# Decoder layer with causal attention, time-warped context and product-key expert lookup

A Trainium2 kernel in raw Bass, and a series of changes to it. Each change is traced through the code, then its result is given.

The kernel runs three phases over 32 batches. The first phase computes attention and a normalised `x1`, and writes distances to the context rows into `dist_d`. In the second, DVE fills a time-warp table in four groups of 32 partitions and climbs back through it, PE folds the path, ACT copies the result into `bounds`, and a pipeline on Pool, PE, DVE, ACT and SP masks, warps, normalises and stores each batch. The third phase applies the product-key lookup. In the first two phases each engine runs its own stages through `pipeline`, which unrolls a peel and then loops, except that Pool's `masks` are fully unrolled in the second; stages of different engines are ordered by counting semaphores, and most pipelined buffers have two or four slots chosen by batch index.

## The inputs

The reference program's inputs, by name, type and shape:

~~~text
x: float32 [32, 256, 256]
ctx_1024: float32 [32, 77, 256]
L0_attn_qkv_w: float32 [48, 256]
L0_attn_qkv_b: float32 [48]
L0_attn_proj_w: float32 [256, 256]
L0_attn_proj_b: float32 [256]
L0_ffn_bn_gamma: float32 [256]
L0_ffn_bn_beta: float32 [256]
L0_ffn_w_q: float32 [2048, 256]
L0_ffn_keys_p: float32 [8, 64, 2, 128]
L0_ffn_down: float32 [16384, 256]
L0_ffn_up: float32 [16384, 256]
~~~

## The kernel

This version passes the check below. Parts that the changes do not touch are left out, as marked.

~~~python
from contextlib import ExitStack
import concourse.bass as bass
from concourse import mybir
F32 = mybir.dt.float32
I32 = mybir.dt.int32
U32 = mybir.dt.uint32
ALU = mybir.AluOpType
ACT = mybir.ActivationFunctionType
AX = mybir.AxisListType
P = 128
BIG = 1e30
TINY = 1e-30
EPS = 1e-5
def decoder_layer(nc, x, xT, ctx_rows_d, ctx_cols_d, wqkvT_d, bqkv_d, projT_d, projb_d, gamma_d, beta_d, wq_d,
                  keysT_d, table_d, out_d):
    NB, S2, C = ctx_rows_d.shape
    T = x.shape[0] // NB
    NT = T // P
    CC = C // P
    HS = wqkvT_d.shape[1] // 3
    NHEAD = C // HS
    TILES = x.shape[0] // P
    KD, NPH, NK = keysT_d.shape
    NH = NPH // 2
    K = 8
    NE, W2 = table_d.shape
    NG = 4
    RG = (S2 + NG - 1) // NG
    RP = NG * RG
    W = T + 1
    assert NB == P // NG and C == T == 2 * P and W2 == 2 * C and NK == 64 and KD == P and NH == 8
    ctx = ExitStack()
    with ctx:
        def sb(name, shape, dt=F32):
            return ctx.enter_context(nc.sbuf_tensor(name, shape, dt))
        def sem(name):
            return ctx.enter_context(nc.semaphore(name))
        x1_d = nc.dram_tensor("x1_scratch", (x.shape[0], C), F32, kind="Internal").ap()
        x2_d = nc.dram_tensor("x2_scratch", (x.shape[0], C), F32, kind="Internal").ap()
        dist_d = nc.dram_tensor("dist_scratch", (NB, RP * T), F32, kind="Internal").ap()
        bank = [ctx.enter_context(nc.psum_tensor(f"bank{i}", [P, 512], F32)) for i in range(8)]
        ident = sb("ident", [P, P])
        places = sb("places", [P, NK])
        GAP = 32
# ... lines 45 to 53 left out
        DN = NK * NK // P * C
# ... lines 55 to 89 left out
        root_ready = sem("root_ready")
        dist_out = [sem(f"dist_out{i}") for i in range(2)]
        cost_in = [sem(f"cost_in{g}") for g in range(NG)]
        table_init = sem("table_init")
        tables_done = sem("tables_done")
        steps_ready = sem("steps_ready")
        entry_done = sem("entry_done")
        jumps_done = sem("jumps_done")
        path_done = sem("path_done")
        bounds_mm = sem("bounds_mm")
        bounds_ready = sem("bounds_ready")
        x1_in = [sem(f"x1_in{i}") for i in range(2)]
        mask_ready = sem("mask_ready")
        warp_mm = sem("warp_mm")
        shift2_ready = sem("shift2_ready")
        rs2_done = sem("rs2_done")
        stats2_done = sem("stats2_done")
        var2_ready = sem("var2_ready")
        std2_ready = sem("std2_ready")
        x2_ready = sem("x2_ready")
        x2_out = [sem(f"x2_out{i}") for i in range(2)]
        x2T_mm = sem("x2T_mm")
        bn_done = sem("bn_done")
        bnvar_ready = sem("bnvar_ready")
        bnstd_ready = sem("bnstd_ready")
        norm_ready = sem("norm_ready")
        pool_rests, dve_rests, act_rests, pe_rests = sem("pool_rests"), sem("dve_rests"), sem("act_rests"), sem("pe_rests")
        x2_in = [sem(f"x2_in{i}") for i in range(2)]
        res_in = sem("res_in")
# ... lines 119 to 145 left out
        ctx_rows = early.enter_context(nc.sbuf_tensor("ctx_rows", [S2, NB, C], F32))
        ctx_norm = early.enter_context(nc.sbuf_tensor("ctx_norm", [RP, NB], F32))
        iota = early.enter_context(nc.sbuf_tensor("iota", [P, T], F32))
        iota_i = early.enter_context(nc.sbuf_tensor("iota_i", [P, T], I32))
        causal = early.enter_context(nc.sbuf_tensor("causal", [P, NT, P], F32))
        wqkv = early.enter_context(nc.sbuf_tensor("wqkv", [P, CC, 2 * GAP + HS], F32))
        bias = early.enter_context(nc.sbuf_tensor("bias", [2 * GAP + HS, 1], F32))
        proj = early.enter_context(nc.sbuf_tensor("proj", [P, C], F32))
        ones = early.enter_context(nc.sbuf_tensor("ones", [P, RP], F32))
        fold = early.enter_context(nc.sbuf_tensor("fold", [P, NB], F32))
        bn = early.enter_context(nc.sbuf_tensor("bn", [P, CC, NB, 6], F32))
        def loop(eng, start, end):
            return nc.Fori(start, end, engines=bass.OrderedEngineSet([eng.engine]), hint_back_edge=True)
        def rest(eng, spare):
            eng.sem_inc(spare, 1)
        def later(b, n):
            return not (isinstance(b, int) and b < n)
        def pipeline(eng, stages, peel, unroll=2, total=NB):
            def step(i, lane):
                for stage, lag, *lanes in stages:
                    if lag is None:
                        stage()
                        continue
                    b = i - lag
                    if not isinstance(b, int) or 0 <= b < total:
                        stage(b, (lane - lag) % (lanes[0] if lanes else 2))
            for i in range(peel):
                step(i, i)
            with loop(eng, 0, (total - peel) // unroll) as j:
                for u in range(unroll):
                    step(j * unroll + (peel + u), peel + u)
            for i in range(total, total + max(lag or 0 for _, lag, *_ in stages)):
                step(i, i)
        def dmas(b, par):
            return 8 * (b - par) + 16
        with ExitStack() as st:
            def sa(name, shape, dt=F32):
                return st.enter_context(nc.sbuf_tensor(name, shape, dt))
# ... lines 184 to 216 left out
            def _(sp):
                def one(ap, b):
                    return ap[bass.ds(b, 1)].rearrange("a p t c -> (a p) t c")
                def load_xT(b, par):
                    if isinstance(b, int) and b == 1:
                        sp.wait_ge(consts, 1)
                        for dst, src in ((projT[:, :], projT_d), (proj[HS:HS + 1, :], projb_d),
                                         (gamma[:, :], gamma_d), (beta[:, :], beta_d)):
                            sp.dma_start(dst, src).then_inc(p_in, 16)
                    if isinstance(b, int) and 2 <= b < 2 + NB // 8:
                        some = slice(8 * (b - 2), 8 * (b - 1))
                        sp.dma_start(ctx_rows[:, some, :], ctx_rows_d[some].rearrange("b s c -> s b c"))\
                            .then_inc(ctx_in[b - 2], 16)
                        sp.dma_start(ctx_cols[:, :, some, :],
                                     ctx_cols_d[:, some].rearrange("(k p) b s -> p k b s", k=CC))\
                            .then_inc(ctx_in[b - 2], 16)
                    if later(b, 2):
                        sp.wait_ge(qkv_mm, b - 1)
                    sp.dma_start(xT_sb[:, par], one(xTb, b)).then_inc(xT_in[par], 16)
                def load_x(b, par):
                    if later(b, 2):
                        sp.wait_ge(sum_done, b - 1)
                    sp.dma_start(x_sb[:, par], one(xb, b)).then_inc(x_in[par], 16)
                def store_x1(b, par):
                    sp.wait_ge(x1_ready, b + 1)
                    sp.dma_start(one(x1b, b), x1_sb[:, par]).then_inc(x1_out[par], 16)
                def store_dist(b, par):
                    sp.wait_ge(root_ready, b + 1)
                    sp.dma_start(dist_d[bass.ds(b, 1)].rearrange("a (i j) -> (a i) j", i=RP),
                                 dist_sb[:, par]).then_inc(dist_out[par], 16)
                for part in range(3):
                    of = slice(HS * part, HS * (part + 1))
                    at = slice(GAP * part, GAP * part + HS)
                    sp.dma_start(wqkv[:, :, at], wqkvT_d[:, of].rearrange("(k p) d -> p k d", k=CC)).then_inc(w_in, 16)
                    sp.dma_start(bias[at, :], bqkv_d[of]).then_inc(w_in, 16)
                pipeline(sp, [(load_xT, 0), (load_x, 5), (store_x1, 7), (store_dist, 10)], 12)
                for par in range(2):
                    sp.wait_ge(x1_out[par], 16 * NB // 2)
                    sp.wait_ge(dist_out[par], 16 * NB // 2)
            @block.gpsimd
            def _(pool):
                pool.memset(wqkv[:, :, HS:GAP], 0.0)
                pool.memset(wqkv[:, :, GAP + HS:2 * GAP], 0.0)
                pool.memset(ones[:, :], 1.0)
                pool.memset(qT[:, :, :], 0.0)
                pool.memset(kT[:, :, :], 0.0)
                pool.memset(vT[:, :, :], 0.0)
                pool.memset(v_sb[:, :, :, :], 0.0)
                pool.memset(proj[:, :], 0.0)
                pool.memset(headT[:, :, :], 1.0)
                pool.memset(ctxm2[:, :, :, :], 0.0)
                pool.memset(ctx_norm[:, :], 0.0)
                pool.memset(eps_col[:, :], EPS)
                pool.memset(ident[:, :], 0.0)
                pool.memset(causal[:, :, :], 1.0)
                pool.iota(iota_i[:, :], [[1, T]], base=0, channel_multiplier=0)
                pool.drain()
                pool.affine_select(out=ident[:, :], in_=ident[:, :], compare_op=ALU.not_equal, fill=1.0, base=0,
                                   pattern=[[-1, P]], channel_multiplier=1)
                pool.affine_select(out=causal[:, :, :], in_=causal[:, :, :], compare_op=ALU.is_ge, fill=0.0,
                                   base=0, pattern=[[0, NT], [1, P]], channel_multiplier=-1)
                pool.drain()
                pool.nop().then_inc(consts, 1)
                def squares(b, par):
                    pool.wait_ge(x1T_ready, b + 1)
                    pool.tensor_tensor(x1sq[:, :, :], x1T[:, par], x1T[:, par], ALU.mult)
                    pool.drain()
                    if later(b, 2):
                        pool.wait_ge(dist_mm, b - 1)
                    pool.tensor_tensor(x1sum[:, par, :], x1sq[:, 0, :], x1sq[:, 1, :], ALU.add).then_inc(sq_ready, 1)
                    pool.drain()
                pipeline(pool, [(squares, 0)], 2)
            @block.tensor
            def _(pe):
# ... lines 291 to 340 left out
                def dist(b, par):
# ... lines 342 to 347 left out
                    pe.wait_ge(sq_ready, b + 1)
                    pe.matmul(ps_dist, ones[:, :], x1sum[:, par, :], start=False, stop=True).then_inc(dist_mm, 1)
                pe.wait_ge(consts, 1)
                pe.wait_ge(w_in, 16 * 6)
                pipeline(pe, [(head, 2), (qkv, 0), (wei, 1), (turn_v, 1), (attn, 3), (turn_x1, 6), (dist, 7)], 10)
            @block.scalar
            def _(act):
                def qkv(b, par):
                    act.wait_ge(qkv_mm, b + 1)
                    if later(b, 2):
                        act.wait_ge(wei_mm, b - 1)
                    act.activation(qT[0:HS, par, :], ps_qkv[0:HS, :], ACT.Identity, bias=bias[0:HS, :])
                    act.activation(kT[0:HS, par, :], ps_qkv[GAP:GAP + HS, :], ACT.Identity, bias=bias[GAP:GAP + HS, :])\
                        .then_inc(qk_ready, 1)
                    if later(b, 2):
                        act.wait_ge(v_mm, b - 1)
                    act.activation(vT[0:HS, par, :], ps_qkv[2 * GAP:, :], ACT.Identity, bias=bias[2 * GAP:, :])\
                        .then_inc(vT_ready, 1)
                def wei_off(b, par):
                    act.wait_ge(weid_ready, b + 1)
                    act.wait_ge(wei_mm, b + 1)
                    if later(b, 2):
                        act.wait_ge(head_mm, b - 1)
                    act.activation(weiT[:, par, 2, :], ps_wei[:, 2, :], ACT.Copy).then_inc(weio_ready, 1)
                def x1_cols(b, par):
                    act.wait_ge(x1T_mm, b + 1)
                    if later(b, 2):
                        act.wait_ge(dist_mm, b - 1)
                        act.wait_ge(sq_ready, b - 1)
                    act.activation(x1T[:, par], ps_x1T[:, :, :], ACT.Copy).then_inc(x1T_ready, 1)
                def ctx_scale(b, par):
                    if not later(b, 1):
                        for part in ctx_in:
                            act.wait_ge(part, 32)
                    if later(b, 2):
                        act.wait_ge(dist_mm, b - 1)
                    rest(act, act_rests)
                    act.activation(ctxm2[:, par, :, 0:S2],
                                   ctx_cols[:, :, bass.ds(b, 1), :].rearrange("p k a s -> p k (a s)"),
                                   ACT.Copy, scale=-2.0).then_inc(ctxm2_ready, 1)
                def head(b, par):
                    act.wait_ge(head_mm, b + 1)
                    if later(b, 2):
                        act.wait_ge(attn_mm, b - 1)
                    act.activation(headT[0:HS, par, :], ps_head[0:HS], ACT.Copy).then_inc(head_ready, 1)
                def std(b, par):
                    act.wait_ge(var_ready, b + 1)
                    act.activation(sd1[:, par, :], mv1[:, par, :, 1], ACT.Sqrt, bias=eps_col[:, :])\
                        .then_inc(std_ready, 1)
                def root(b, par):
                    act.wait_ge(dist_ready, b + 1)
                    act.activation(dist_sb[:, par, :], dist_sb[:, par, :], ACT.Sqrt).then_inc(root_ready, 1)
                act.wait_ge(consts, 1)
                act.wait_ge(w_in, 16 * 6)
                pipeline(act, [(root, 9), (head, 2), (qkv, 0), (wei_off, 1), (ctx_scale, 6), (x1_cols, 6), (std, 4)], 12)
            @block.vector
            def _(dve):
                def v(b, par):
                    dve.wait_ge(v_mm, b + 1)
                    if later(b, 2):
                        dve.wait_ge(head_mm, b - 1)
                    dve.tensor_copy(v_sb[:, par, :, 0:HS], ps_v[:, :, 0:HS]).then_inc(v_ready, 1)
                def wei_diag(b, par):
                    dve.wait_ge(wei_mm, b + 1)
                    if later(b, 2):
                        dve.wait_ge(head_mm, b - 1)
                    dve.tensor_tensor(weiT[:, par, 0:2, :], ps_wei[:, 0:2, :], causal[:, :, :], ALU.mult)\
                        .then_inc(weid_ready, 1)
                def dist(b, par):
                    dve.wait_ge(dist_mm, b + 1)
                    if later(b, 2):
                        dve.wait_ge(dist_out[par], dmas(b, par) - 16)
                    dve.tensor_scalar(dist_sb[:, par, :], ps_dist, ctx_norm[:, bass.ds(b, 1)], TINY, ALU.add, ALU.max)\
                        .then_inc(dist_ready, 1)
                def residual(b, par):
                    dve.wait_ge(attn_mm, b + 1)
                    dve.wait_ge(x_in[par], dmas(b, par))
                    dve.tensor_tensor(y1[:, par], ps_attn, x_sb[:, par], ALU.add).then_inc(sum_done, 1)
                def recip(b, par):
                    dve.wait_ge(std_ready, b + 1)
                    dve.reciprocal(rs1[:, par, :], sd1[:, par, :])
                def settle():
                    dve.drain()
                def stats(b, par):
                    for t in range(NT):
                        dve.bn_stats(out=st1[:, par, t, :], in_=y1[:, par, t, :])
                def aggr(b, par):
                    for t in range(NT):
                        last = dve.bn_aggr(out=mv1[:, par, t, :], in_=st1[:, par, t, :])
                    last.then_inc(var_ready, 1)
                def scale(b, par):
                    if later(b, 2):
                        dve.wait_ge(x1_out[par], dmas(b, par) - 16)
                        dve.wait_ge(x1T_mm, b - 1)
                    for t in range(NT):
                        last = dve.tensor_scalar(x1_sb[:, par, t, :], y1[:, par, t, :], mv1[:, par, t, 0:1],
                                                 rs1[:, par, t:t + 1], ALU.subtract, ALU.mult)
                    last.then_inc(x1_ready, 1)
                def norms(b, par):
                    if isinstance(b, int) and b < NB // 8:
                        dve.wait_ge(ctx_in[b], 32)
                        for k in range(8 * b, 8 * b + 8):
                            dve.tensor_tensor_reduce(out=sq_scr[:, k % 8, :], in0=ctx_rows[:, k, :],
                                                     in1=ctx_rows[:, k, :], scale=1.0, scalar=0.0, op0=ALU.mult,
                                                     op1=ALU.add, accum_out=ctx_norm[0:S2, k:k + 1])
                def setup(b, par):
                    if not later(b, 1):
                        dve.wait_ge(p_in, 64)
                        dve.tensor_reduce(proj[0:HS, :], projT[:, :].rearrange("d (c h) -> d c h", h=NHEAD), AX.X,
                                          ALU.add).then_inc(setup_v, 1)
                        dve.tensor_copy(iota[:, :], iota_i[:, :])
                        dve.tensor_copy(places[:, :], iota_i[:, 0:NK])
                        dve.tensor_reduce(fold[:, :], ident[:, :].rearrange("p (g b) -> p b g", g=NG), AX.X, ALU.add)
                dve.wait_ge(consts, 1)
                pipeline(dve, [(residual, 4), (recip, 5), (dist, 8), (wei_diag, 1), (v, 1), (setup, 1), (settle, None),
                               (norms, 4), (stats, 4), (scale, 5), (settle, None), (aggr, 4)], 10)
        with ExitStack() as st:
            def sw(name, shape, dt=F32):
                return st.enter_context(nc.sbuf_tensor(name, shape, dt))
            cost = shared[:, 0 * RG * T:1 * RG * T]
            acc = sw("acc", [P, (RG + 1) * W])
            best = sw("best", [P, RG * T])
            is_left = shared[:, 1 * RG * T:2 * RG * T]
            entry = shared[:, 2 * RG * T:3 * RG * T]
            picked = sw("picked", [P, 2, T])
            path = sw("path", [P, RG + 1])
            steps = sw("steps", [P, T])
            lo_hi = sw("lo_hi", [P, 2, RP])
            bounds = sw("bounds", [RP, 2, NB])
            wq_rows = sw("wq_rows", [P, NPH, C])
            keysT = sw("keysT", [P, NPH, NK])
            below = sw("below", [S2, 2, T])
            mask = sw("mask", [S2, 2, T])
            x1_sb = sw("x1_again", [P, 2, NT, C])
            st2 = sw("st2", [P, 2, NT, 6])
            mv2 = sw("mv2", [P, 2, NT, 2])
            sd2 = sw("sd2", [P, 2, NT])
            rs2 = sw("rs2", [P, 2, NT])
            nb2 = sw("nb2", [P, 2, NT])
            x2_sb = sw("x2_sb", [P, 2, NT, C])
            ps_bounds = bank[0][0:RP, 0:2 * NB].rearrange("p (a b) -> p a b", a=2)
            ps_warp = [bank[i][:, :].rearrange("p (t c) -> p t c", t=NT) for i in (1, 2, 5, 6)]
            ps_x2T = [bank[3 + i][:, :].rearrange("p (c t) -> p c t", c=CC) for i in range(2)]
            ps_key = [bank[4 + i] for i in range(4)]
            x1b = x1_d.rearrange("(b t p) c -> b p t c", b=NB, t=NT)
            x2b = x2_d.rearrange("(b t p) c -> b p t c", b=NB, t=NT)
            acc3 = acc[:, :].rearrange("p (r w) -> p r w", w=W)
            best3 = best[:, :].rearrange("p (r t) -> p r t", t=T)
            left3 = is_left[:, :].rearrange("p (r t) -> p r t", t=T)
            entry3 = entry[:, :].rearrange("p (r t) -> p r t", t=T)
            SCALE = 2.0 * T
            MID, END = RG // 2, 3 * RG // 4
            ps_dn = [bank[5 + i][:, :].rearrange("p (k c e) -> p k c e", k=CC, c=2) for i in range(2)]
            by_parity = table_d[0:NK * NK].rearrange("(h j b) w -> b h j w", b=2, j=NK // 2)
            block = st.enter_context(nc.Block())
            @block.sync
            def _(sp):
                for g in range(NG):
                    sp.dma_start(cost[NB * g:NB * (g + 1), :], dist_d[:, RG * T * g:RG * T * (g + 1)])\
                        .then_inc(cost_in[g], 16)
                sp.dma_start(keysT[:, :, :], keysT_d).then_inc(wq_in, 16)
                sp.dma_start(wq_rows[:, :, :], wq_d.rearrange("(g d) c -> d g c", g=NPH)).then_inc(wq_in, 16)
                def one(ap, b):
                    return ap[bass.ds(b, 1)].rearrange("a p t c -> (a p) t c")
                def load(b, par):
                    if later(b, 2):
                        sp.wait_ge(warp_mm, b - 1)
                    sp.dma_start(x1_sb[:, par], one(x1b, b)).then_inc(x1_in[par], 16)
                def store(b, par):
                    sp.wait_ge(x2_ready, b + 1)
                    sp.dma_start(one(x2b, b), x2_sb[:, par]).then_inc(x2_out[par], 16)
                sp.wait_ge(tables_done, 1)
                sp.wait_ge(jumps_done, 1)
                for i in range(4):
                    some = slice(8 * i, 8 * (i + 1))
                    for b in range(2):
                        sp.dma_start(dn[P // 2 * b:P // 2 * (b + 1), some, :], by_parity[b][:, some, 0:C])\
                            .then_inc(dn_in[i], 16)
                pipeline(sp, [(load, 0), (store, 3)], 6)
                for par in range(2):
                    sp.wait_ge(x2_out[par], 16 * NB // 2)
                for n in range(2):
                    sp.dma_start(x2_tile[:, n], x2_d[n * 2 * P:(n + 1) * 2 * P].rearrange("(a p) c -> p a c", a=2))\
                        .then_inc(x2_in[n], 16)
            @block.gpsimd
            def _(pool):
                pool.memset(acc3[:, :, 0:1], BIG)
                pool.memset(acc[0:NB, 1:W], BIG)
                pool.drain()
                pool.memset(acc[0:NB, 0:1], 0.0)
                pool.drain()
                short = S2 - RG * (NG - 1)
                pool.memset(acc3[P - NB:P, short + 1:, 1:W], BIG)
                pool.memset(best[P - NB:P, short * T:], BIG)
                pool.drain()
                pool.memset(lo_hi[:, :, :], 0.0)
                pool.memset(path[:, :], 0.0)
                pool.drain()
                pool.nop().then_inc(table_init, 1)
                pool.wait_ge(entry_done, 1)
                pool.tensor_copy(best3[:, MID:END, 0:1], entry3[:, MID:END, 0:1])
                pool.tensor_tensor(best3[:, MID:END, 1:T], entry3[:, MID:END, 1:T], entry3[:, MID:END, 0:T - 1], ALU.subtract)
                pool.drain()
                pool.nop().then_inc(jumps_done, 1)
                pool.wait_ge(bounds_ready, 1)
                def masks(b, par):
                    if later(b, 2):
                        pool.wait_ge(warp_mm, b - 1)
                    pool.tensor_scalar(mask[:, par, :], iota[0:S2, :], bounds[0:S2, 0, b:b + 1], None, ALU.is_ge)
                    pool.tensor_scalar(below[:, par, :], iota[0:S2, :], bounds[0:S2, 1, b:b + 1], None, ALU.is_le)
                    pool.drain()
                    pool.tensor_tensor(mask[:, par, :], mask[:, par, :], below[:, par, :], ALU.mult).then_inc(mask_ready, 1)
                for b in range(NB):
                    masks(b, b % 2)
            @block.scalar
            def _(act):
                act.activation(steps[:, :], iota[:, :], ACT.Copy, scale=1.0 / SCALE).then_inc(steps_ready, 1)
                act.wait_ge(keymap_mm, 1)
                for i in range(4):
                    kc = act.activation(keymap[:, i // 2, (i % 2) * 512:(i % 2 + 1) * 512], ps_key[i][:, :], ACT.Copy)
                kc.then_inc(keymap_done, 1)
                for q in range(NK // 4):
                    act.wait_ge(dnT_mm, q + 1)
                    act.activation(dnT[:, :, 2 * q:2 * q + 2, :], ps_dn[q % 2], ACT.Copy).then_inc(dnT_ready, 1)
                act.wait_ge(bounds_mm, 1)
                act.activation(bounds[:, :, :], ps_bounds[:, :, :], ACT.Copy, scale=SCALE).then_inc(bounds_ready, 1)
                def std(b, par):
                    act.wait_ge(var2_ready, b + 1)
                    act.activation(sd2[:, par, :], mv2[:, par, :, 1], ACT.Sqrt, bias=eps_col[:, :])\
                        .then_inc(std2_ready, 1)
                def norm(b, lane):
                    par = lane % 2
                    act.wait_ge(shift2_ready, b + 1)
                    if later(b, 2):
                        act.wait_ge(x2_out[par], dmas(b, par) - 16)
                        act.wait_ge(x2T_mm, b - 1)
                    for t in range(NT):
                        last = act.activation(x2_sb[:, par, t, :], ps_warp[lane][:, t, :], ACT.Identity,
                                              scale=rs2[:, par, t:t + 1], bias=nb2[:, par, t:t + 1])
                    last.then_inc(x2_ready, 1)
                pipeline(act, [(norm, 4, 4), (std, 3)], 8, unroll=4)
                act.wait_ge(bnvar_ready, 1)
                act.activation(bn_tmp[:, :], bn_mv[:, :, 1], ACT.Sqrt, bias=eps_col[:, :]).then_inc(bnstd_ready, 1)
            @block.tensor
            def _(pe):
                pe.wait_ge(wq_in, 32)
                for c in range(CC):
                    for g in range(NPH):
                        mm = pe.matmul(ps_key[2 * c + g // NH][:, (g % NH) * NK:(g % NH + 1) * NK],
                                       wq_rows[:, g, c * P:(c + 1) * P], keysT[:, g, :], start=True, stop=True)
                mm.then_inc(keymap_mm, 1)
                pe.wait_ge(keymap_done, 1)
                for q in range(NK // 4):
                    if q % 4 == 0:
                        pe.wait_ge(dn_in[q // 4], 32)
                    if q >= 2:
                        pe.wait_ge(dnT_ready, q - 1)
                    for k in range(CC):
                        for c in range(2):
                            mm = pe.transpose(ps_dn[q % 2][:, k, c, :], dn[:, 2 * q + c, k * P:(k + 1) * P], ident[:, :])
                    mm.then_inc(dnT_mm, 1)
                pe.wait_ge(path_done, 1)
                for a in range(2):
                    mm = pe.matmul(ps_bounds[:, a, :], lo_hi[:, a, :], fold[:, :], start=True, stop=True)
                mm.then_inc(bounds_mm, 1)
                def warp(b, lane):
                    par = lane % 2
                    pe.wait_ge(mask_ready, b + 1)
                    pe.wait_ge(x1_in[par], dmas(b, par))
                    if later(b, 4):
                        pe.wait_ge(x2_ready, b - 3)
                    for t in range(NT):
                        pe.matmul(ps_warp[lane][:, t, :], mask[:, par, t * P:(t + 1) * P],
                                  ctx_rows[:, bass.ds(b, 1), :].rearrange("s a c -> s (a c)"),
                                  start=True, stop=False)
                        mm = pe.matmul(ps_warp[lane][:, t, :], ident[:, :], x1_sb[:, par, t, :], start=False, stop=True)
                    mm.then_inc(warp_mm, 1)
                def turn(b, par):
                    pe.wait_ge(x2_ready, b + 1)
                    if later(b, 2):
                        pe.wait_ge(bn_done, b - 1)
                    for c in range(CC):
                        for t in range(NT):
                            mm = pe.transpose(ps_x2T[par][:, c, t * P:(t + 1) * P],
                                              x2_sb[:, par, t, c * P:(c + 1) * P], ident[:, :])
                    mm.then_inc(x2T_mm, 1)
                pipeline(pe, [(turn, 4), (warp, 1, 4)], 8, unroll=4)
            @block.vector
            def _(dve):
                dve.wait_ge(table_init, 1)
                for g in range(NG):
                    q = slice(NB * g, NB * (g + 1))
                    rows = min(RG, S2 - RG * g)
                    dve.wait_ge(cost_in[g], 16)
                    if g:
                        dve.tensor_copy(acc[q, 0:W], acc[NB * (g - 1):NB * g, RG * W:(RG + 1) * W])
                        dve.drain()
                    def row(w, t):
                        dve.tensor_tensor(best[q, bass.ds(t, T)], acc[q, bass.ds(w + 1, T)], acc[q, bass.ds(w, T)],
                                          ALU.min)
                        dve.drain()
                        dve.tensor_tensor_scan(acc[q, bass.ds(w + W + 1, T)], best[q, bass.ds(t, T)],
                                               cost[q, bass.ds(t, T)], BIG, ALU.min, ALU.add)
                        dve.drain()
                    for r in range(rows):
                        row(r * W, r * T)
                dve.tensor_tensor(left3, acc3[:, 1:, 0:T], best3, ALU.is_ge)
                dve.tensor_tensor(entry3, acc3[:, 0:RG, 0:T], acc3[:, 0:RG, 1:W], ALU.is_le)
                dve.wait_ge(steps_ready, 1)
                dve.drain()
                dve.scalar_tensor_tensor(out=best3, in0=entry3, scalar=-0.75 / SCALE,
                                         in1=steps[:, None, :].to_broadcast([P, RG, T]), op0=ALU.mult, op1=ALU.add)
                dve.drain()
                for lo, hi in ((MID, RG), (0, MID)):
                    rows = slice(lo * T, hi * T)
                    dve.tensor_tensor_scan(entry[:, rows], is_left[:, rows], best[:, rows], 0.0, ALU.add, ALU.min)
                    dve.drain()
                    dve.nop().then_inc(entry_done, 1)
                for lo, hi in ((END, RG), (0, MID)):
                    dve.tensor_copy(best3[:, lo:hi, 0:1], entry3[:, lo:hi, 0:1])
                    last = dve.tensor_tensor(best3[:, lo:hi, 1:T], entry3[:, lo:hi, 1:T], entry3[:, lo:hi, 0:T - 1],
# ... lines 669 to 671 left out
                def climb(q, r, t, par):
                    dve.scalar_tensor_tensor(out=picked[q, par, :], in0=steps[q, :], scalar=path[q, bass.ds(r + 1, 1)],
                                             in1=best[q, bass.ds(t, T)], op0=ALU.is_le, op1=ALU.mult,
                                             accum_out=path[q, bass.ds(r, 1)])
                    dve.drain()
                for g in range(NG - 1, -1, -1):
                    q, rows = slice(NB * g, NB * (g + 1)), min(RG, S2 - RG * g)
                    if g == NG - 1:
                        dve.memset(path[q, rows:rows + 1], (T - 1) / SCALE)
                    else:
                        dve.tensor_copy(path[q, RG:RG + 1], path[NB * (g + 1):NB * (g + 2), 0:1])
                    dve.drain()
                    for r in range(rows - 1, -1, -1):
                        climb(q, r, r * T, r % 2)
                for g in range(NG):
                    q, rows = slice(NB * g, NB * (g + 1)), min(RG, S2 - RG * g)
                    for a in range(2):
                        dve.tensor_copy(lo_hi[q, a, RG * g:RG * g + rows], path[q, a:a + rows])
                dve.drain()
                dve.nop().then_inc(path_done, 1)
                def stats(b, lane):
                    dve.wait_ge(warp_mm, b + 1)
                    for t in range(NT):
                        last = dve.bn_stats(out=st2[:, lane % 2, t, :], in_=ps_warp[lane][:, t, :])
                    last.then_inc(stats2_done, 1)
                def aggr(b, par):
                    dve.wait_ge(stats2_done, b + 1)
                    rest(dve, dve_rests)
                    for t in range(NT):
                        last = dve.bn_aggr(out=mv2[:, par, t, :], in_=st2[:, par, t, :])
                    last.then_inc(var2_ready, 1)
                def recip(b, par):
                    dve.wait_ge(std2_ready, b + 1)
                    dve.reciprocal(rs2[:, par, :], sd2[:, par, :]).then_inc(rs2_done, 1)
                def shift(b, par):
                    dve.wait_ge(rs2_done, b + 1)
                    rest(dve, dve_rests)
                    dve.scalar_tensor_tensor(out=nb2[:, par, :], in0=mv2[:, par, :, 0], scalar=-1.0,
                                             in1=rs2[:, par, :], op0=ALU.mult, op1=ALU.mult)\
                        .then_inc(shift2_ready, 1)
                def chan_stats(b, par):
                    dve.wait_ge(x2T_mm, b + 1)
                    for c in range(CC):
                        last = dve.bn_stats(out=bn[:, c, bass.ds(b, 1), :].rearrange("p a s -> p (a s)"),
                                            in_=ps_x2T[par][:, c, :])
                    last.then_inc(bn_done, 1)
                pipeline(dve, [(recip, 3), (stats, 2, 4), (shift, 3), (chan_stats, 5), (aggr, 2)], 8, unroll=4)
                dve.drain()
                for c in range(CC):
                    last = dve.bn_aggr(out=bn_mv[:, c, :], in_=bn[:, c, :, :].rearrange("p b s -> p (b s)"))
                last.then_inc(bnvar_ready, 1)
                dve.wait_ge(bnstd_ready, 1)
                dve.reciprocal(bn_scale[:, :], bn_tmp[:, :])
                dve.drain()
                dve.tensor_tensor(bn_scale[:, :], bn_scale[:, :], gamma[:, :], ALU.mult)
                dve.drain()
                dve.tensor_tensor(bn_tmp[:, :], bn_mv[:, :, 0], bn_scale[:, :], ALU.mult)
                dve.drain()
                dve.tensor_tensor(bn_shift[:, :], beta[:, :], bn_tmp[:, :], ALU.subtract).then_inc(norm_ready, 1)
        early.close()
        with ExitStack() as st:
            def se(name, shape, dt=F32):
                return st.enter_context(nc.sbuf_tensor(name, shape, dt))
            HK = NH * K
            GROUPS = TILES // 2
            H2 = P // 2
            NQ = 16
            TQ = P // NQ
            NA = NQ // 2
            LQ = NK // NQ
            SLOTS = 4
# ... lines 743 to 783 left out
            def half(i):
                return slice(H2 * i, H2 * (i + 1))
            def scores_of(g, a):
                if isinstance(g, int) and g < 2 and g != a:
                    return ps_score01 if a else ps_score10
                return ps_score[0] if isinstance(g, int) and g == 1 else ps_score[a]
            def vals_of(g):
                return ps_vals0 if isinstance(g, int) and g == 0 else ps_vals
            def within(g, n):
                return not isinstance(g, int) or g + n < GROUPS
            block = st.enter_context(nc.Block())
            @block.sync
            def _(sp):
                def one(ap, g):
                    return ap[bass.ds(g, 1)].rearrange("g p a c -> (g p) a c")
                def store(g):
                    sp.wait_ge(y_ready, g + 1)
                    sp.dma_start(one(outg, g), yo[:, :, :]).then_inc(y_out, 16)
                def load_res(g):
                    if later(g, 1):
                        sp.wait_ge(y_out, 16 * g)
                    sp.dma_start(yo[:, :, :], one(resg, g)).then_inc(res_in, 16)
                def load_tile(g, par):
                    sp.wait_ge(xT_mm, g - 1)
                    sp.dma_start(x2_tile[:, par], one(x2g, g)).then_inc(x2_in[par], 16)
                for c in range(2):
                    sp.dma_start(up[half(c), :, :], rows_d[:, :, C:2 * C]).then_inc(up_in, 16)
                load_res(0)
                def step(g, par):
                    if within(g, 2):
                        load_tile(g + 2, par)
                    if later(g, 1):
                        store(g - 1)
                        load_res(g)
                groups(sp, step)
                store(GROUPS - 1)
                sp.wait_ge(y_out, 16 * GROUPS)
            @block.gpsimd
            def _(pool):
                def gated(g, par, q):
                    pool.wait_ge(hot_ready, g * NQ + (q + 1))
                    rest(pool, pool_rests)
                    lo = hot[:, q % SLOTS, 1]
                    pool.tensor_tensor(lo, lo, valsT[:, par, 2, TQ * q:TQ * (q + 1), None].to_broadcast([P, TQ, NK]),
                                       ALU.mult).then_inc(gated_ready, 1)
                def step(g, par):
                    for q in range(NQ):
                        gated(g, par, q)
                groups(pool, step)
            @block.tensor
            def _(pe):
                def turn(g, par):
                    pe.wait_ge(x2_in[par], 8 * (g - par) + 16)
                    if later(g, 1):
# ... lines 838 to 959 left out
            def _(act):
# ... lines 961 to 969 left out
                def raw_in(g, par):
# ... lines 971 to 973 left out
                    act.activation(x2T[:, par].rearrange("p k c m -> p k m c"),
                                   ps_xT.rearrange("p k (m c) -> p k m c", c=2), ACT.Copy).then_inc(x2T_ready, 1)
                def gates(g, a):
                    act.wait_ge(sel_ready, 2 * g + (a + 1))
# ... lines 978 to 982 left out
                def vals_cols(g, par):
                    act.wait_ge(valsT_mm, g + 1)
                    rest(act, act_rests)
                    act.activation(valsT[:, par], vals_of(g), ACT.Copy).then_inc(valsT_ready, 1)
                def gelu(g, par, q):
                    act.wait_ge(h_mm, g * NQ + (q + 1))
                    rest(act, act_rests)
                    act.activation(gelh[par][:, LQ * q:LQ * (q + 1), :], ps_h[q % 2], ACT.Gelu).then_inc(gel_ready, 1)
                def std(g):
                    act.wait_ge(var3_ready, g + 1)
                    rest(act, act_rests)
                    act.activation(sd3[:, :], mv3[:, :, 1], ACT.Sqrt, bias=eps_col[:, :]).then_inc(std3_ready, 1)
                act.wait_ge(norm_ready, 1)
                norm_in(0)
# ... lines 997 to 1028 left out
            def _(dve):
# ... lines 1030 to 1083 left out
                def coefs(g, par, n):
# ... lines 1085 to 1091 left out
                    last.then_inc(coef_ready, 1)
                def norm(g):
                    dve.wait_ge(out_mm, g + 1)
                    dve.wait_ge(res_in, 16 * (g + 1))
# ... lines 1096 to 1104 left out
                    last.then_inc(var3_ready, 1)
                def scale(g):
                    dve.wait_ge(std3_ready, g + 1)
                    dve.reciprocal(rs3[:, :], sd3[:, :])
# ... lines 1109 to 1137 left out
def kernel(x, ctx_1024, L0_attn_qkv_w, L0_attn_qkv_b, L0_attn_proj_w, L0_attn_proj_b, L0_ffn_bn_gamma,
# ... lines 1139 to 1143 left out
    B, T, C = x.shape
# ... lines 1145 to 1166 left out
    for name, v in ins.items():
        arrays[f"in_{name}"] = v
        args.append(nc.dram_tensor(f"in_{name}", v.shape, mybir.dt.from_np(v.dtype), kind="ExternalInput").ap())
    args.append(nc.dram_tensor("out_y", (B * T, C), mybir.dt.float32, kind="ExternalOutput").ap())
# ... lines 1171 to 1174 left out
~~~

## The check

Each version is built for the chip and then run in the instruction-level simulator with its race detector on. The run must end, and the outputs must be finite and agree with the reference within bounds. A version can fail by a data race (a PSUM bank conflict among them), a semaphore race, a deadlock, NaN or inf, wrong values, a read of memory that it has not written, or a refusal by the build. The simulator fills memory that was never written with NaN and refuses most reads of bytes that still belong to an earlier tile.

## Change 1, to the kernel above

~~~diff
--- before.py
+++ after.py
@@ -477,7 +477,9 @@
             wq_rows = sw("wq_rows", [P, NPH, C])
             keysT = sw("keysT", [P, NPH, NK])
             below = sw("below", [S2, 2, T])
-            mask = sw("mask", [S2, 2, T])
+            short_of = sw("short_of", [S2, 2, T])
+            above = sw("above", [S2, 4, T])
+            mask = sw("mask", [S2, 4, T])
             x1_sb = sw("x1_again", [P, 2, NT, C])
             st2 = sw("st2", [P, 2, NT, 6])
             mv2 = sw("mv2", [P, 2, NT, 2])
@@ -502,9 +504,6 @@
             block = st.enter_context(nc.Block())
             @block.sync
             def _(sp):
-                for g in range(NG):
-                    sp.dma_start(cost[NB * g:NB * (g + 1), :], dist_d[:, RG * T * g:RG * T * (g + 1)])\
-                        .then_inc(cost_in[g], 16)
                 sp.dma_start(keysT[:, :, :], keysT_d).then_inc(wq_in, 16)
                 sp.dma_start(wq_rows[:, :, :], wq_d.rearrange("(g d) c -> d g c", g=NPH)).then_inc(wq_in, 16)
                 def one(ap, b):
@@ -536,6 +535,7 @@
                 pool.drain()
                 pool.memset(acc[0:NB, 0:1], 0.0)
                 pool.drain()
+                pool.nop().then_inc(table_init, 1)
                 short = S2 - RG * (NG - 1)
                 pool.memset(acc3[P - NB:P, short + 1:, 1:W], BIG)
                 pool.memset(best[P - NB:P, short * T:], BIG)
~~~

This change adds the buffers `short_of` and `above`, deepens `mask` to four slots, removes SP's loads of `cost` from `dist_d`, and adds an earlier `table_init` increment on Pool. Two things are to be checked: whether each `cost_in[g]` reaches 16 with `cost` filled before `row` reads it, and whether `table_init` at 1 covers every Pool memset that DVE's table work depends on.

DVE's loop over `g` issues `dve.wait_ge(cost_in[g], 16)` ahead of every `row` of that group. The diff deletes the four loads that fill `cost` and end in `.then_inc(cost_in[g], 16)`, and leaves the wait. `cost_in[0]` stands at 0 against 16, so DVE stops at g = 0.

The `entry_done` increments lie behind that wait on DVE. Pool stops at `pool.wait_ge(entry_done, 1)` with 0, ahead of its `jumps_done` increment. SP must pass `sp.wait_ge(tables_done, 1)` and `sp.wait_ge(jumps_done, 1)` before its `dn` loads, so `dn_in[0]` stays at 0 against 32 and PE stops. ACT then waits at `act.wait_ge(dnT_mm, q + 1)` with 0 against 1. No engine can move: a deadlock.

The early nop raises `table_init` to 1 before the memsets of the tails of `acc3` and `best`, of `lo_hi` and of `path`. DVE waits only for 1, so the comparison that writes `left3`, which reads `acc3[:, 1:, 0:T]` and `best3`, is not ordered behind them. This is a second fault, but DVE meets the `cost_in` wait before any such read.

Verdict: it deadlocks.

Result: the version deadlocked.

~~~text
DeadlockException: Deadlock detected!
simulate(): machine quiescent with 52 timeline(s) still parked — deadlock:
  core 0 I-1539: parked on SemWait { wait: SyncWait { sync_type: semaphore, id: 146, ant_name: Some("tables_done"), wait_mode: sem_ge_imm, wait_value: Some(1), wait_reg: None }, receive_overhead_ns: 0 }
  core 0 I-1634: parked on SemWait { wait: SyncWait { sync_type: semaphore, id: 148, ant_name: Some("entry_done"), wait_mode: sem_ge_imm, wait_value: Some(1), wait_reg: None }, receive_overhead_ns: 35 }
  core 0 I-1635: parked on DeviceAcquire { device: Engine { engine: Pool, component: WAIT_STAGE }, role: OTHER, parts: DeviceParts { mask: 65535, mode: 0 } }
  core 0 I-1636: parked on DeviceAcquire { device: Engine { engine: Pool, component: WAIT_STAGE }, role: OTHER, parts: DeviceParts { mask: 65535, mode: 0 } }
[cut]
~~~

## Change 2, to the kernel above

~~~diff
--- before.py
+++ after.py
@@ -99,6 +99,8 @@
         bounds_mm = sem("bounds_mm")
         bounds_ready = sem("bounds_ready")
         x1_in = [sem(f"x1_in{i}") for i in range(2)]
+        short_ready = sem("short_ready")
+        above_ready = sem("above_ready")
         mask_ready = sem("mask_ready")
         warp_mm = sem("warp_mm")
         shift2_ready = sem("shift2_ready")
@@ -477,7 +479,9 @@
             wq_rows = sw("wq_rows", [P, NPH, C])
             keysT = sw("keysT", [P, NPH, NK])
             below = sw("below", [S2, 2, T])
-            mask = sw("mask", [S2, 2, T])
+            short_of = sw("short_of", [S2, 2, T])
+            above = sw("above", [S2, 4, T])
+            mask = sw("mask", [S2, 4, T])
             x1_sb = sw("x1_again", [P, 2, NT, C])
             st2 = sw("st2", [P, 2, NT, 6])
             mv2 = sw("mv2", [P, 2, NT, 2])
@@ -551,12 +555,14 @@
                 pool.nop().then_inc(jumps_done, 1)
                 pool.wait_ge(bounds_ready, 1)
                 def masks(b, par):
-                    if later(b, 2):
-                        pool.wait_ge(warp_mm, b - 1)
-                    pool.tensor_scalar(mask[:, par, :], iota[0:S2, :], bounds[0:S2, 0, b:b + 1], None, ALU.is_ge)
                     pool.tensor_scalar(below[:, par, :], iota[0:S2, :], bounds[0:S2, 1, b:b + 1], None, ALU.is_le)
                     pool.drain()
-                    pool.tensor_tensor(mask[:, par, :], mask[:, par, :], below[:, par, :], ALU.mult).then_inc(mask_ready, 1)
+                    pool.wait_ge(above_ready, b + 1)
+                    if later(b, 4):
+                        pool.wait_ge(warp_mm, b - 3)
+                    pool.tensor_tensor(mask[:, b % 4, :], above[:, b % 4, :], below[:, par, :], ALU.mult)\
+                        .then_inc(mask_ready, 1)
+                    pool.drain()
                 for b in range(NB):
                     masks(b, b % 2)
             @block.scalar
@@ -570,7 +576,23 @@
                     act.wait_ge(dnT_mm, q + 1)
                     act.activation(dnT[:, :, 2 * q:2 * q + 2, :], ps_dn[q % 2], ACT.Copy).then_inc(dnT_ready, 1)
                 act.wait_ge(bounds_mm, 1)
-                act.activation(bounds[:, :, :], ps_bounds[:, :, :], ACT.Copy, scale=SCALE).then_inc(bounds_ready, 1)
+                act.activation(bounds[:, 0, :], ps_bounds[:, 0, :], ACT.Copy, scale=4.0 * SCALE)
+                act.activation(bounds[:, 1, :], ps_bounds[:, 1, :], ACT.Copy, scale=SCALE).then_inc(bounds_ready, 1)
+                act.wait_ge(bounds_ready, 1)
+                def ramps(b, par):
+                    if later(b, 2):
+                        act.wait_ge(above_ready, b - 1)
+                        rest(act, act_rests)
+                    act.activation(short_of[:, par, :], iota[0:S2, :], ACT.Relu, scale=-4.0,
+                                   bias=bounds[0:S2, 0, bass.ds(b, 1)]).then_inc(short_ready, 1)
+                def aboves(b, lane):
+                    par = lane % 2
+                    act.wait_ge(short_ready, b + 1)
+                    if later(b, 4):
+                        act.wait_ge(mask_ready, b - 3)
+                    rest(act, act_rests)
+                    act.activation(above[:, lane, :], short_of[:, par, :], ACT.Relu, scale=-1.0, bias=ones[0:S2, 0:1])\
+                        .then_inc(above_ready, 1)
                 def std(b, par):
                     act.wait_ge(var2_ready, b + 1)
                     act.activation(sd2[:, par, :], mv2[:, par, :, 1], ACT.Sqrt, bias=eps_col[:, :])\
@@ -585,7 +607,7 @@
                         last = act.activation(x2_sb[:, par, t, :], ps_warp[lane][:, t, :], ACT.Identity,
                                               scale=rs2[:, par, t:t + 1], bias=nb2[:, par, t:t + 1])
                     last.then_inc(x2_ready, 1)
-                pipeline(act, [(norm, 4, 4), (std, 3)], 8, unroll=4)
+                pipeline(act, [(aboves, 1, 4), (ramps, 0), (std, 5), (norm, 6, 4)], 12, unroll=4)
                 act.wait_ge(bnvar_ready, 1)
                 act.activation(bn_tmp[:, :], bn_mv[:, :, 1], ACT.Sqrt, bias=eps_col[:, :]).then_inc(bnstd_ready, 1)
             @block.tensor
@@ -617,7 +639,7 @@
                     if later(b, 4):
                         pe.wait_ge(x2_ready, b - 3)
                     for t in range(NT):
-                        pe.matmul(ps_warp[lane][:, t, :], mask[:, par, t * P:(t + 1) * P],
+                        pe.matmul(ps_warp[lane][:, t, :], mask[:, lane, t * P:(t + 1) * P],
                                   ctx_rows[:, bass.ds(b, 1), :].rearrange("s a c -> s (a c)"),
                                   start=True, stop=False)
                         mm = pe.matmul(ps_warp[lane][:, t, :], ident[:, :], x1_sb[:, par, t, :], start=False, stop=True)
@@ -631,7 +653,7 @@
                             mm = pe.transpose(ps_x2T[par][:, c, t * P:(t + 1) * P],
                                               x2_sb[:, par, t, c * P:(c + 1) * P], ident[:, :])
                     mm.then_inc(x2T_mm, 1)
-                pipeline(pe, [(turn, 4), (warp, 1, 4)], 8, unroll=4)
+                pipeline(pe, [(turn, 6), (warp, 3, 4)], 12, unroll=4)
             @block.vector
             def _(dve):
                 dve.wait_ge(table_init, 1)
@@ -715,7 +737,7 @@
                         last = dve.bn_stats(out=bn[:, c, bass.ds(b, 1), :].rearrange("p a s -> p (a s)"),
                                             in_=ps_x2T[par][:, c, :])
                     last.then_inc(bn_done, 1)
-                pipeline(dve, [(recip, 3), (stats, 2, 4), (shift, 3), (chan_stats, 5), (aggr, 2)], 8, unroll=4)
+                pipeline(dve, [(recip, 5), (stats, 4, 4), (shift, 5), (aggr, 4), (chan_stats, 7)], 12, unroll=4)
                 dve.drain()
                 for c in range(CC):
                     last = dve.bn_aggr(out=bn_mv[:, c, :], in_=bn[:, c, :, :].rearrange("p b s -> p (b s)"))
~~~

This change moves the lower-bound comparison from Pool to two ACT Relu stages, makes `mask` four deep, and shifts the ACT, PE and DVE lags. Two things are to be checked: whether `aboves` yields exactly 1 where `iota` reaches the bound and 0 elsewhere, and whether `above_ready`, `mask_ready` and `warp_mm` protect every slot of `above` and `mask` without a cycle of waits.

`steps` holds iota/512, and `best3` lies 0.75/512 lower where `entry3` is 1, so the scan leaves entries of j/512 or (j − 0.75)/512. `climb` sums their differences, which telescopes to one entry. Hence 4 × 512 × bound is an integer, exact in fp32. `ramps` forms relu(4·lo − 4·iota): 0 once iota reaches lo, otherwise an integer of at least 1. `aboves` forms relu(1 − that), exactly 1 or 0.

`masks(b)` waits for `above_ready` b + 1 and, from b = 4, `warp_mm` b − 3: `aboves(b)` has written and `warp(b - 4)` has read slot b % 4. `aboves(b)` waits for `mask_ready` b − 3, so `masks(b - 4)` has read its slot.

By pipeline step, ACT's s waits on DVE's s − 1, PE's s − 2 and `masks(s - 5)`. DVE's s waits on ACT's s and PE's s − 1. PE's s waits on ACT's s, DVE's s − 1 and `masks(s - 3)`, which needs ACT's s − 2 and PE's s − 4. SP's `load(s - 3)`, which PE's s needs, and `store(s - 8)`, which ACT's s needs, stand on earlier steps of ACT and PE. Every chain falls to earlier steps, so no cycle closes.

Verdict: it passes the check.

Result: the version passed the check.

## Change 3, to the kernel above

~~~diff
--- before.py
+++ after.py
@@ -715,7 +715,7 @@
                         last = dve.bn_stats(out=bn[:, c, bass.ds(b, 1), :].rearrange("p a s -> p (a s)"),
                                             in_=ps_x2T[par][:, c, :])
                     last.then_inc(bn_done, 1)
-                pipeline(dve, [(recip, 3), (stats, 2, 4), (shift, 3), (chan_stats, 5), (aggr, 2)], 8, unroll=4)
+                pipeline(dve, [(recip, 5), (stats, 4, 4), (shift, 5), (aggr, 4), (chan_stats, 7)], 12, unroll=4)
                 dve.drain()
                 for c in range(CC):
                     last = dve.bn_aggr(out=bn_mv[:, c, :], in_=bn[:, c, :, :].rearrange("p b s -> p (b s)"))
~~~

This change adds two to every lag of DVE's warp pipeline, places `aggr` ahead of `chan_stats`, and raises the peel to 12. Two things are to be checked: whether the new DVE order forms no cycle of waits with the unchanged PE and ACT pipelines, and whether `aggr` overwrites a slot of `mv2` only after `std` and `shift` have read it.

DVE now issues, in each step, `recip(b)`, `stats(b + 1)`, `shift(b)`, `aggr(b + 1)`, `chan_stats(b - 2)`. PE issues `turn(b)` before `warp(b + 3)`, and ACT `norm(b)` before `std(b + 1)`. `norm(b)` needs `shift(b)`, which lies behind `recip(b)` and `stats(b + 1)`. The first needs `std(b)`, behind `norm(b - 1)`; the second needs `warp(b + 1)`, behind `turn(b - 2)`, which waits for `norm(b - 2)` and `chan_stats(b - 4)`. `chan_stats(b - 2)` waits only for `turn(b - 2)`. Each path back to a `norm` loses at least one batch, so no cycle closes.

`mv2` has two slots, so `aggr(b)` overwrites what `std(b - 2)` and `shift(b - 2)` read. One step earlier, `recip(b - 2)` waited for `std2_ready` b − 1, so `std(b - 2)` is complete. `shift(b - 2)` is issued ahead of `stats(b)`, and `aggr(b)` waits for `stats2_done` b + 1, the completion of `stats(b)`. The Trainium skill's page "PSUM — Partial Sum Buffer" states that VectorE's queue is strict FIFO, so that read is over too.

Verdict: it passes the check.

Result: the version passed the check.

## Change 4, on top of change 2

~~~diff
--- before.py
+++ after.py
@@ -737,7 +737,7 @@
                         last = dve.bn_stats(out=bn[:, c, bass.ds(b, 1), :].rearrange("p a s -> p (a s)"),
                                             in_=ps_x2T[par][:, c, :])
                     last.then_inc(bn_done, 1)
-                pipeline(dve, [(recip, 5), (stats, 4, 4), (shift, 5), (aggr, 4), (chan_stats, 7)], 12, unroll=4)
+                pipeline(dve, [(recip, 3), (stats, 2, 4), (shift, 3), (chan_stats, 5), (aggr, 2)], 8, unroll=4)
                 dve.drain()
                 for c in range(CC):
                     last = dve.bn_aggr(out=bn_mv[:, c, :], in_=bn[:, c, :, :].rearrange("p b s -> p (b s)"))
~~~

This change gives DVE's warp pipeline its earlier lags, peel of 8 and order with `chan_stats` ahead of `aggr`, leaving the other engines alone. Two things are to be checked: whether `chan_stats` ahead of `aggr` forms no cycle of waits with ACT's `std` ahead of `norm`, and whether `stats` reads the `ps_warp` lane that `warp` filled for that batch.

In each step ACT issues `std(b + 1)` and then `norm(b)`; DVE issues `recip(b)`, `stats(b + 1)`, `shift(b)`, `chan_stats(b - 2)`, `aggr(b + 1)`. `norm(b)` thus stands behind `std(b + 1)`, which needs `aggr(b + 1)`, which stands behind `chan_stats(b - 2)`. That stage needs `turn(b - 2)`, which waits for `norm(b - 2)` and `chan_stats(b - 4)`, both earlier.

`stats(b + 1)` needs `warp(b + 1)`, behind the same `turn(b - 2)`, and `masks(b + 1)`. That mask needs `aboves(b + 1)`, issued in ACT's step b + 2, and `warp(b - 3)`; `std(b + 1)` comes in step b + 6. `recip(b)` needs `std(b)`, a step before `std(b + 1)`. Every path falls back, so no cycle closes.

`warp` has lag 3 and peel 12, `stats` lag 2 and peel 8. Both pipelines unroll by four, so each stage's lane is b % 4 and both use `ps_warp[b % 4]`. `stats(b)` waits for `warp_mm` b + 1. `warp(b + 4)` waits for `x2_ready` b + 1, and `norm(b)` follows `shift(b)`, which DVE issues after `stats(b)`. The lane holds the right batch.

Verdict: it passes the check.

Result: the version passed the check.

## Change 5, on top of change 2

~~~diff
--- before.py
+++ after.py
@@ -639,7 +639,7 @@
                     if later(b, 4):
                         pe.wait_ge(x2_ready, b - 3)
                     for t in range(NT):
-                        pe.matmul(ps_warp[lane][:, t, :], mask[:, lane, t * P:(t + 1) * P],
+                        pe.matmul(ps_warp[lane][:, t, :], mask[:, par, t * P:(t + 1) * P],
                                   ctx_rows[:, bass.ds(b, 1), :].rearrange("s a c -> s (a c)"),
                                   start=True, stop=False)
                         mm = pe.matmul(ps_warp[lane][:, t, :], ident[:, :], x1_sb[:, par, t, :], start=False, stop=True)
~~~

This change makes `warp` index `mask` by `par` instead of by `lane`. Two things are to be checked: whether the slot of `mask` that `warp` reads for batch `b` is the one that `masks` wrote for `b`, and whether Pool's wait on `warp_mm` for `b - 3` keeps that slot from being overwritten until `warp` has read it.

Pool writes `mask[:, b % 4, :]` in `masks(b)`. In `warp`, `par` is `lane % 2`, which is b % 2. Batches 0 and 1 match, but `warp(2)` reads slot 0 while `masks(2)` filled slot 2. What `warp(2)` reads is the mask of batch 0 or of batch 4, never its own.

`masks(4)` writes slot 0. Its wait is `pool.wait_ge(warp_mm, b - 3)`, which is 1, and `warp(0)` alone supplies that. Its other wait, `above_ready` 5, needs `aboves(4)`, which ACT issues after `mask_ready` 1. Neither depends on `warp(2)`. On the other side, `warp(2)` waits for `mask_ready` 3, which covers `masks(0)` to `masks(2)` only, and for `x1_in[0]` 32. So `masks(4)` may write slot 0 before, during or after the matmuls of `warp(2)` read it.

The read of `mask` and that Pool write have no semaphore between them: a data race. The wrong mask is a second fault, which would show in the outputs; the race is met first because it arises at the matmul of batch 2, long before outputs are compared.

Verdict: it fails with a data race.

Result: the version failed with a data race.

~~~text
RaceCondition: Single-core race (core 0)
READ(mask) without proper synchronization with prior op WRITE(mask) which is Pool instruction #105, but this READ is only synchronized with Pool instructions through #101.
Prior Instruction I-1666 :  PL TensorTensor wait:S[warp_mm]>=1 out=[dt.float32@mask_set:[[1024, 77], [1, 256]]] in=[dt.float32@above_set:[[1024, 77], [1, 256]], dt.float32@below_set:[[512, 77], [1, 256]]] op=AluOpType.mult  update:S[mask_ready]++1
Current Instruction I-2275 :  PE Matmult wait:S[x1_in0]>=32 out=[dt.float32@bank5_set:[[512, 128], [1, 256]]] in=[dt.float32@ctx_rows_set+512:[[8192, 77], [1, 256]], dt.float32@mask_set:[[1024, 77], [1, 128]]] start_tensor_calc=True stop_tensor_calc=False tile_size=(128, 128) tile_position=(0, 0) 
~~~
